# Reciprocal square roots for the key/value layer norm and the last chunk of the second layer norm: starting value moved from Vector to Pool as a power, with one Newton step left on Vector

A Trainium2 kernel in raw Bass, reviewed for correctness before it was run.

## The reference

~~~python
import numpy as np
import jax
import jax.numpy as jnp
def _softmax(x, axis=-1):
    return jax.nn.softmax(x, axis=axis)
def _gelu(x):
    return jax.nn.gelu(x, approximate=True)
def _silu(x):
    return jax.nn.silu(x)
def _sigmoid(x):
    return jax.nn.sigmoid(x)
def _layernorm(x, axis=-1, eps=1e-05):
    m = jnp.mean(x, axis=axis, keepdims=True)
    v = jnp.var(x, axis=axis, keepdims=True)
    return (x - m) / jnp.sqrt(v + eps)
def _scatter_add(tgt, idx, src, axis=0):
    return tgt.at[idx].add(src)
def _segment_sum(src, seg, n):
    return jax.ops.segment_sum(src, seg, n)
kernel_name = 'mk_gps_d1_gnn_r32_d725ef'
def setup_inputs(seed: int=0):
    np.random.seed(seed)
    _w = jnp.asarray
    def _rec_inputs():
        import jax
        import jax.numpy as jnp
        _gk = jax.random.key(seed)
        x = 0.0001755 + 0.9998 * jax.random.normal(jax.random.fold_in(_gk, 1), (3125, 256), jnp.float32)
        src = jax.random.randint(jax.random.fold_in(_gk, 2), (50000,), 0, 3125, jnp.int32)
        dst = jnp.minimum((3125 * jax.random.uniform(jax.random.fold_in(_gk, 3), (50000,)) ** 2.0).astype(jnp.int32), 99999)
        _o = jnp.argsort(dst, stable=True)
        src = src[_o]
        dst = dst[_o]
        edge_attr_64 = jax.random.uniform(jax.random.fold_in(_gk, 11), (50000, 64), jnp.float32, 0.0, 1)
        return (x, src, dst, edge_attr_64)
    x, src, dst, edge_attr_64 = _rec_inputs()
    def _L0_gnn_setup():
        import jax, jax.numpy as jnp
        import numpy as np
        N, E, HID, NRBF = (10000, 10000, 256, 64)
        key = jax.random.key(seed)
        ks = jax.random.split(key, 12)
        def lin(k, fin, fout):
            bound = 1.0 / np.sqrt(fin)
            kw, kb = jax.random.split(k)
            W = jax.random.uniform(kw, (fin, fout), jnp.float32, -bound, bound)
            b = jax.random.uniform(kb, (fout,), jnp.float32, -bound, bound)
            return (W, b)
        W1, b1 = lin(ks[0], NRBF, HID)
        W2, b2 = lin(ks[1], HID, HID)
        U1, c1 = lin(ks[2], 2 * HID, HID)
        U2, c2 = lin(ks[3], HID, HID)
        h = jax.random.normal(ks[4], (N, HID), jnp.float32)
        edge_index = jax.random.randint(ks[5], (2, E), 0, N, jnp.int64)
        rbf = jax.random.uniform(ks[6], (E, NRBF), jnp.float32)
        return {'h': h, 'edge_index': edge_index, 'rbf': rbf, 'W1': W1, 'b1': b1, 'W2': W2, 'b2': b2, 'U1': U1, 'c1': c1, 'U2': U2, 'c2': c2}
    _L0_gnn_all = _L0_gnn_setup()
    _L0_gnn_in = {k: v for k, v in _L0_gnn_all.items() if k in ('W1', 'b1', 'W2', 'b2', 'U1', 'c1', 'U2', 'c2')}
    del _L0_gnn_all
    def _L0_mix_setup():
        import jax, jax.numpy as jnp
        import numpy as np
        import math
        EMBED = 256
        HEADS = 4
        HEAD_DIM = EMBED // HEADS
        OUT_DIM = 256
        LN_EPS = 1e-05
        def _qkv_init(key):
            spread = math.sqrt(3.0 / EMBED)
            gain, delta = (0.01, 0.01)
            w = jax.random.uniform(key, (EMBED, EMBED), minval=-spread, maxval=spread) * gain
            return w + delta * jnp.eye(EMBED, dtype=w.dtype)
        def _layer_norm(x, g, b):
            mu = jnp.mean(x, axis=-1, keepdims=True)
            var = jnp.mean(jnp.square(x - mu), axis=-1, keepdims=True)
            return (x - mu) * jax.lax.rsqrt(var + LN_EPS) * g + b
        def _split_heads(x, B, S):
            return x.reshape(B, S, HEADS, HEAD_DIM).transpose(0, 2, 1, 3)
        key = jax.random.key(seed)
        ks = jax.random.split(key, 6)
        seq = jax.random.normal(ks[0], (4, 256, EMBED), dtype=jnp.float32)
        wq = _qkv_init(ks[1])
        wk = _qkv_init(ks[2])
        wv = _qkv_init(ks[3])
        bound = 1.0 / math.sqrt(EMBED)
        wo = jax.random.uniform(ks[4], (OUT_DIM, EMBED), minval=-bound, maxval=bound)
        bo = jax.random.uniform(ks[5], (OUT_DIM,), minval=-bound, maxval=bound)
        ln_k_g = jnp.ones((HEAD_DIM,), jnp.float32)
        ln_k_b = jnp.zeros((HEAD_DIM,), jnp.float32)
        ln_v_g = jnp.ones((HEAD_DIM,), jnp.float32)
        ln_v_b = jnp.zeros((HEAD_DIM,), jnp.float32)
        return {'seq': seq, 'wq': wq, 'wk': wk, 'wv': wv, 'wo': wo, 'bo': bo, 'ln_k_g': ln_k_g, 'ln_k_b': ln_k_b, 'ln_v_g': ln_v_g, 'ln_v_b': ln_v_b}
    _L0_mix_all = _L0_mix_setup()
    _L0_mix_in = {k: v for k, v in _L0_mix_all.items() if k in ('wq', 'wk', 'wv', 'wo', 'bo', 'ln_k_g', 'ln_k_b', 'ln_v_g', 'ln_v_b')}
    del _L0_mix_all
    def _L0_ffn_setup():
        import jax, jax.numpy as jnp
        import numpy as np
        D_MODEL = 256
        N_EXPERTS = 16
        HIDDEN = 512
        SCALE = 0.02
        key = jax.random.key(seed)
        ks = jax.random.split(key, 5)
        x = jax.random.normal(ks[0], (4, 256, D_MODEL), dtype=jnp.float32)
        gate_w = jax.random.normal(ks[1], (D_MODEL, N_EXPERTS), dtype=jnp.float32) * SCALE
        gate_b = jnp.zeros((N_EXPERTS,), dtype=jnp.float32)
        w1 = jax.random.normal(ks[2], (N_EXPERTS, D_MODEL, HIDDEN), dtype=jnp.float32) * SCALE
        w2 = jax.random.normal(ks[3], (N_EXPERTS, D_MODEL, HIDDEN), dtype=jnp.float32) * SCALE
        w3 = jax.random.normal(ks[4], (N_EXPERTS, HIDDEN, D_MODEL), dtype=jnp.float32) * SCALE
        return {'x': x, 'gate_w': gate_w, 'gate_b': gate_b, 'w1': w1, 'w2': w2, 'w3': w3}
    _L0_ffn_all = _L0_ffn_setup()
    _L0_ffn_in = {k: v for k, v in _L0_ffn_all.items() if k in ('gate_w', 'gate_b', 'w1', 'w2', 'w3')}
    del _L0_ffn_all
    return {'x': x, 'src': src, 'dst': dst, 'edge_attr_64': edge_attr_64, 'L0_gnn_W1': _L0_gnn_in['W1'], 'L0_gnn_b1': _L0_gnn_in['b1'], 'L0_gnn_W2': _L0_gnn_in['W2'], 'L0_gnn_b2': _L0_gnn_in['b2'], 'L0_gnn_U1': _L0_gnn_in['U1'], 'L0_gnn_c1': _L0_gnn_in['c1'], 'L0_gnn_U2': _L0_gnn_in['U2'], 'L0_gnn_c2': _L0_gnn_in['c2'], 'L0_mix_wq': _L0_mix_in['wq'], 'L0_mix_wk': _L0_mix_in['wk'], 'L0_mix_wv': _L0_mix_in['wv'], 'L0_mix_wo': _L0_mix_in['wo'], 'L0_mix_bo': _L0_mix_in['bo'], 'L0_mix_ln_k_g': _L0_mix_in['ln_k_g'], 'L0_mix_ln_k_b': _L0_mix_in['ln_k_b'], 'L0_mix_ln_v_g': _L0_mix_in['ln_v_g'], 'L0_mix_ln_v_b': _L0_mix_in['ln_v_b'], 'L0_ffn_gate_w': _L0_ffn_in['gate_w'], 'L0_ffn_gate_b': _L0_ffn_in['gate_b'], 'L0_ffn_w1': _L0_ffn_in['w1'], 'L0_ffn_w2': _L0_ffn_in['w2'], 'L0_ffn_w3': _L0_ffn_in['w3']}
def reference(x, src, dst, edge_attr_64, L0_gnn_W1, L0_gnn_b1, L0_gnn_W2, L0_gnn_b2, L0_gnn_U1, L0_gnn_c1, L0_gnn_U2, L0_gnn_c2, L0_mix_wq, L0_mix_wk, L0_mix_wv, L0_mix_wo, L0_mix_bo, L0_mix_ln_k_g, L0_mix_ln_k_b, L0_mix_ln_v_g, L0_mix_ln_v_b, L0_ffn_gate_w, L0_ffn_gate_b, L0_ffn_w1, L0_ffn_w2, L0_ffn_w3):
    import jax
    import jax.numpy as jnp
    def _L0_gnn_ref(h, edge_index, rbf, W1, b1, W2, b2, U1, c1, U2, c2):
        import jax, jax.numpy as jnp
        import numpy as np
        N, E, HID, NRBF = (10000, 10000, 256, 64)
        src, dst = (edge_index[0], edge_index[1])
        gate = jax.nn.sigmoid(jax.nn.silu(rbf @ W1 + b1) @ W2 + b2)
        msg = gate * h[src]
        aggr = jax.ops.segment_sum(msg, dst, num_segments=h.shape[0])
        upd = jax.nn.silu(jnp.concatenate([h, aggr], axis=-1) @ U1 + c1) @ U2 + c2
        return h + upd
    def _L0_mix_ref(seq, wq, wk, wv, wo, bo, ln_k_g, ln_k_b, ln_v_g, ln_v_b):
        import jax, jax.numpy as jnp
        import numpy as np
        import math
        EMBED = 256
        HEADS = 4
        HEAD_DIM = EMBED // HEADS
        OUT_DIM = 256
        LN_EPS = 1e-05
        def _qkv_init(key):
            spread = math.sqrt(3.0 / EMBED)
            gain, delta = (0.01, 0.01)
            w = jax.random.uniform(key, (EMBED, EMBED), minval=-spread, maxval=spread) * gain
            return w + delta * jnp.eye(EMBED, dtype=w.dtype)
        def _layer_norm(x, g, b):
            mu = jnp.mean(x, axis=-1, keepdims=True)
            var = jnp.mean(jnp.square(x - mu), axis=-1, keepdims=True)
            return (x - mu) * jax.lax.rsqrt(var + LN_EPS) * g + b
        def _split_heads(x, B, S):
            return x.reshape(B, S, HEADS, HEAD_DIM).transpose(0, 2, 1, 3)
        B, S, _ = seq.shape
        q = _split_heads(seq @ wq.T, B, S)
        k = _split_heads(seq @ wk.T, B, S)
        v = _split_heads(seq @ wv.T, B, S)
        k = _layer_norm(k, ln_k_g, ln_k_b)
        v = _layer_norm(v, ln_v_g, ln_v_b)
        kv = jnp.einsum('bhsd,bhse->bhde', k, v) / S
        ga = jnp.einsum('bhsd,bhde->bhse', q, kv)
        ga = ga.transpose(0, 2, 1, 3).reshape(B, S, EMBED)
        return ga @ wo.T + bo
    def _L0_ffn_ref(x, gate_w, gate_b, w1, w2, w3):
        import jax, jax.numpy as jnp
        import numpy as np
        D_MODEL = 256
        N_EXPERTS = 16
        HIDDEN = 512
        SCALE = 0.02
        n_experts = w1.shape[0]
        logits = jnp.einsum('bsd,de->bse', x, gate_w) + gate_b
        probs = jax.nn.softmax(logits, axis=-1)
        top_probs, top_idx = jax.lax.top_k(probs, 2)
        top_probs = top_probs / jnp.sum(top_probs, axis=-1, keepdims=True)
        dispatch = jnp.sum(jax.nn.one_hot(top_idx, n_experts, dtype=x.dtype) * top_probs[..., None], axis=-2)
        h1 = jnp.einsum('bsd,edh->bseh', x, w1)
        h2 = jnp.einsum('bsd,edh->bseh', x, w2)
        hidden = jax.nn.silu(h1) * h2
        expert_out = jnp.einsum('bseh,eho->bseo', hidden, w3)
        return jnp.einsum('bseo,bse->bso', expert_out, dispatch)
    edge_index = jnp.stack([src, dst])
    xn = _layernorm(x, axis=-1)
    x = x + _L0_gnn_ref(xn, edge_index, edge_attr_64, L0_gnn_W1, L0_gnn_b1, L0_gnn_W2, L0_gnn_b2, L0_gnn_U1, L0_gnn_c1, L0_gnn_U2, L0_gnn_c2) + _L0_mix_ref(xn[None], L0_mix_wq, L0_mix_wk, L0_mix_wv, L0_mix_wo, L0_mix_bo, L0_mix_ln_k_g, L0_mix_ln_k_b, L0_mix_ln_v_g, L0_mix_ln_v_b)[0]
    x = x + _L0_ffn_ref(_layernorm(x, axis=-1)[None], L0_ffn_gate_w, L0_ffn_gate_b, L0_ffn_w1, L0_ffn_w2, L0_ffn_w3)[0]
    return x
_drawn_inputs = setup_inputs
def setup_inputs(seed=0):
    import zlib
    import numpy as np
    out = dict(_drawn_inputs(seed))
    spreads = {'L0_mix_ln_k_g': (1.0, 0.6),
     'L0_mix_ln_k_b': (0.0, 0.8),
     'L0_mix_ln_v_g': (1.0, 0.6),
     'L0_mix_ln_v_b': (0.0, 0.8),
     'L0_ffn_gate_b': (0.0, 0.8)}
    factors = {'edge_attr_64': 8.0,
     'L0_gnn_W1': 7.81,
     'L0_gnn_b1': 8.0,
     'L0_gnn_W2': 7.594,
     'L0_gnn_b2': 27.245,
     'L0_gnn_c1': 8.0,
     'L0_gnn_c2': 3.126,
     'L0_mix_wq': 8.0,
     'L0_mix_wk': 8.0,
     'L0_mix_wv': 8.0,
     'L0_mix_wo': 8.0,
     'L0_mix_bo': 3.091,
     'L0_ffn_gate_w': 7.388,
     'L0_ffn_w1': 6.792,
     'L0_ffn_w2': 6.72,
     'L0_ffn_w3': 6.709}
    for name, (base, spread) in spreads.items():
        noise = np.random.default_rng([zlib.crc32(name.encode()), seed]).standard_normal(out[name].shape)
        drawn = base * np.exp(spread * noise) if base else spread * noise
        out[name] = jnp.asarray(drawn.astype(out[name].dtype))
    for name, factor in factors.items():
        out[name] = (out[name] * factor).astype(out[name].dtype)
    return out
~~~

## The kernel before

This version passed the check below.

Parts that the change does not touch are left out, as marked.

~~~python
import concourse.bass as bass
import concourse.mybir as mybir
from contextlib import ExitStack
f32 = mybir.dt.float32
f32r = mybir.dt.float32r
bf16 = mybir.dt.bfloat16
i32 = mybir.dt.int32
ALU = mybir.AluOpType
ACT = mybir.ActivationFunctionType
X = mybir.AxisListType.X
P = 128
N, D, E, RB = 3125, 256, 50000, 64
DC = D // P
NT = -(-N // P)
NP = NT * P
LAST = N - (NT - 1) * P
EG = 512
ET = EG // P
NG = -(-E // EG)
EP = NG * EG
W = 96
FW = 2 * W
NW = -(-NP // FW)
AW = NW * FW
FAR = 1 << 20
HEADS, HD = 4, 64
NX, HF = 16, 512
HC = HF // P
SB = 256
CHUNKS = ((0, 6), (6, 12), (12, 16), (16, 20), (20, NT))
NB = -(-NT // 2)
XN2AT = {3: (0, 2), 4: (2, 4), 5: (4, 6), 6: (6, 8), 7: (8, 10), 8: (10, 12), 9: (12, 14), 10: (14, 18), 11: (18, 20)}
RCUT = (0, 6, 12, NT)
XN2B = 4
TCUT = (0, 6, 12, 18, NT)
NTC = len(TCUT) - 1
TAILB = (6, 7, 0, 1)
RBANK = (2, 3, 4)
XCUT = (0, 2, 4, 10, 16, NT - 1)
KLAG = 9
KVCUT = (0, 6, 12, 18, 22, NT)
XB = 4
HB = 4
CAPB = (2 * N - NX) // SB + NX
CAPB += CAPB % 2
LOWP = (2 * N - 1) // (2 * SB)
NS = CAPB * SB // P
PARTS = ((0, 0), (0, 1), (1, 0))
EPS = 1e-5
MAGIC = 1597463007.0
def nothing():
    pass
def ds(start, size):
    return bass.ds(start, size)
def in_pairs(eng, n, body, peeled=False):
    if peeled:
        body(0, 0, 0)
# ... lines 58 to 72 left out
def gps_layer(nc, x_d, src_d, dst_d, first_d, rbf_d, W1_d, b1_d, W2_d, b2_d, U1_d, c1_d, U2_d, c2_d,
              wq_d, wkvT_d, woT_d, bo_d, kg_d, kb_d, vg_d, vb_d, gw_d, gb_d, w1_d, w2_d, w3_d, out_d):
    xn_d = nc.dram_tensor("xn_rows", (NP, D), f32).ap()
    XW = D + 2
    xn2_d = nc.dram_tensor("xn2_rows", (NP, XW), f32).ap()
    ctx = ExitStack()
    with ctx:
        def sb(name, shape, dt=f32):
            return ctx.enter_context(nc.sbuf_tensor(name, shape, dt))
        def sem(name):
            return ctx.enter_context(nc.semaphore(name))
# ... lines 84 to 109 left out
        mv = sb("mv", [P, NT, 2])
        rstd = sb("rstd", [P, NT])
        v_a = sb("v_a", [P, NT * 8])
        v_b = sb("v_b", [P, NT * 8])
        v_c = sb("v_c", [P, NT * 8])
        ssq = sb("ssq", [P, NT * 8])
        kvr = sb("kvr", [P, NT * 8])
        v_p = sb("v_p", [P, DC * 8])
        M = wkv[:, :, 0:D]
        big = sb("big", [P, NT * 2 * D])
        def part(mem, at, *shape):
            size = 1
            for n in shape:
                size *= n
            ap = mem[:, at:at + size]
            if len(shape) == 3:
                return ap.rearrange("p (a b c) -> p a b c", a=shape[0], b=shape[1])
            return ap if len(shape) == 1 else ap.rearrange("p (a b) -> p a b", a=shape[0])
        kvc = part(big, 0, NT, 2 * D)
        agg = part(big, 0, DC, AW)
        EV = DC * AW
        th = [part(big, EV + ET * D * i, ET, D) for i in range(2)]
        hgx = sb("hgx", [P, 2 * ET * D])
        r_v, r_u, r_w = (part(hgx, 1536 + 64 * i, 48) for i in range(3))
        xn = [sb(f"xn{i}", [P, D])[:, :] for i in range(2)] + [part(hgx, 512 + D * i, D) for i in range(2)]
        hg = [part(big, EV + ET * D * (2 + i), ET, D) for i in range(2)] + \
# ... lines 136 to 142 left out
        U1s = [part(fr, 6656 + 1024 * k, 2 * DC, D) for k in range(2)]
        UMs = [part(fr, 8704 + 1024 * k, 2 * DC, D) for k in range(2)]
        xns = [[part(fr, 512 * (2 * i + k), DC, 2 * P) for k in range(2)] for i in range(2)]
        ags = [[part(fr, 2048 + 512 * (2 * i + k), DC, 2 * P) for k in range(2)] for i in range(2)]
        sts = [[part(fr, (4096, 10752)[i] + 512 * k, DC, 2 * P) for k in range(2)] for i in range(2)]
        ws = [[part(fr, 1024 * (2 * r + k), 4, D) for k in range(2)] for r in range(3)]
        xTs = [[part(fr, 6144 + 512 * (2 * i + k), DC, SB) for k in range(2)] for i in range(2)]
        hids = [[part(fr, 8192 + HC * SB * (2 * i + k), HC, SB) for k in range(2)] for i in range(2)]
        srcs = sb("srcs", [P, NG * ET], i32)
        dstf = sb("dstf", [P, NG * ET])
        rel = sb("rel", [P, NG * ET])
        dsti = rel[:, :].bitcast(i32)
        basef = sb("basef", [P, NG])
        basei = sb("basei", [P, NG], i32)
        left_p = sb("left_p", [P, 1])
        flag = sb("flag", [P, 1], i32)
        rbf = [sb(f"rbf{i}", [P, EG]) for i in range(2)]
        cover = rbf[1][:, 0:NG * ET]
        below = rbf[0][:, 0:NG * ET]
        h1f = sb("h1f", [P, DC, EG])
        oh = [sb(f"oh{i}", [P, ET, FW]) for i in range(2)]
        idx = [sb(f"idx{i}", [P, ET], i32) for i in range(2)]
        sq = [h1f[:, i, :] for i in range(2)]
        oflat = [oh[i][:, :, :].rearrange("p s w -> p (s w)") for i in range(2)]
        xt2 = [oflat[i % 2][:, i // 2 * D:(i // 2 + 1) * D].rearrange("p (c q) -> p c q", c=DC) for i in range(4)]
        khs = [oflat[i][:, 0:2 * (P + 2)].rearrange("p (j c) -> p j c", j=2) for i in range(2)]
        vhs = [oflat[i][:, 2 * (P + 2):2 * (P + 2) + D] for i in range(2)]
        hflat = h1f[:, :, :].rearrange("p c e -> p (c e)")
        MX = EV + ET * D * 5
        kvt = part(big, MX, DC, P)
        kv_t = part(big, MX + 256, DC, P)
        kv_r = part(big, MX + 512, DC, P)
        A1 = part(big, MX + 512, DC, D)
        kv_s = v_b[:, 0:DC]
        sst = [part(hflat, 512 * i, DC, 2 * P) for i in range(2)]
        lg = part(big, EV, NT, NX)
        ohk = part(big, EV + 400, NT, 2, NX)
        t_b = part(big, EV + 1200, NT, 2, NX)
        me, cu = ([part(big, EV + 2000 + 448 * k + NX * (a + r), NX, b - a + 1)
                   for r, (a, b) in enumerate(zip(RCUT, RCUT[1:]))] for k in range(2))
        mask = [part(big, EV + 2896 + 112 * min(r, 1) * 1, NX, b - a + 1)
                for r, (a, b) in enumerate(((0, 6), (12, NT)))]
        t_a = part(big, EV + 3232, 8, NX)
        tcmp = part(big, EV + 3360, CAPB, NX)
# ... lines 187 to 190 left out
        texp_f = part(big, EV + 4112, CAPB)
        rank = part(big, EV + 4160, NT, 2).bitcast(i32)
        slo = part(big, EV + 4224, NT, 2).bitcast(i32)
        shi = part(big, EV + 4288, NT, 2).bitcast(i32)
        hsel = part(big, EV + 4352, NT, 2)
        hif = part(big, EV + 4416, NT, 2)
# ... lines 197 to 199 left out
        tB = [marks(mem, at, (b - a) * 2 * NS).rearrange("p (n v w) -> p n v w", v=2, w=NS)
              for (mem, at), a, b in zip(((flat3(U1), 0), (flat3(h1f), 0), (flat3(wkv), 0), (big, EV + 4608)),
                                         TCUT, TCUT[1:])]
        tE = [marks(mem, at, (b - a) * NS).rearrange("p (n w) -> p n w", w=NS)
              for (mem, at), a, b in zip(((rbf[0], 0), (rbf[1], 0), (big, EV + 5728), (oflat[1], 0)), TCUT, TCUT[1:])]
        c_i = sb("c_i", [P, NX], i32)
        texp = sb("texp", [P, CAPB], i32)
        lastp = sb("lastp", [P, 1], i32)
        wts = part(hgx, 64, NT, 2)
        exw = part(hgx, 128 + 3 * NS, NT)
        tab = part(hgx, 128, NS).bitcast(i32)
        dest = part(hgx, 128 + NS, NS).bitcast(i32)
        wslot = part(hgx, 128 + 2 * NS, NS)
        tf = [part(big, EV + 128 * i, NS) for i in range(2)]
        kth = part(big, EV + 256, NS, 2)
        w_own = part(hgx, 8, 2, 2)
        sloti = [part(big, EV + 448 + 96 * i, NS).bitcast(i32) for i in range(3)]
        upto = wq[:, 0, 0:P]
        wst = [[part(big, 1024 * (2 * r + i), 4, D) for i in range(2)] for r in range(3)]
# ... lines 219 to 224 left out
        ps = ctx.enter_context(nc.psum_tensor("ps", [P, 8, 512], f32))
        s_par = sem("params_in")
        s_wkv = sem("wkv_in")
        s_cen = sem("wkv_centred")
        s_x = [sem(f"x_in{i}") for i in range(len(XCUT))]
        s_cb = sem("node_biases_in")
        s_edge = sem("edge_tables_in")
        s_src = sem("src_in")
        s_const = sem("constants_made")
        s_pc = sem("pool_steps")
        s_xpad = sem("x_padding_zeroed")
        s_dve = sem("vector_steps")
        s_wsum = sem("wkv_heads_summed")
        s_left = sem("uncovered_marked")
        s_xn = sem("xn_made")
        s_xnst = [sem(f"xn_stored{i}") for i in range(XB)]
        s_tp = sem("xn_transposed")
        s_xt = sem("xt_copied")
        s_kv = sem("kv_projected")
        s_kvd = sem("kv_drained")
        s_sq = sem("squares_summed")
        s_kvr = sem("kv_rstd_made")
        s_kh = sem("k_scaled")
        s_vh = sem("v_scaled")
        s_khp = sem("kv_summed")
        s_mx = sem("mix_products")
        s_mv = sem("mix_vector")
        s_rbf = [sem(f"rbf_in{i}") for i in range(2)]
        s_whi = sem("edge_weights_high")
        s_wlow = sem("edge_weights_low")
        s_rhi = sem("rbf_high")
        s_rlo = sem("rbf_low")
        s_hhi = sem("edge_hidden_high")
        s_hlo = sem("edge_hidden_low")
        s_w1 = sem("edge_w1_done")
        s_silu = sem("edge_silu_done")
        s_w2 = sem("edge_w2_done")
        s_zb = sem("edge_bias_added")
# ... lines 263 to 328 left out
        NPAR = 21
        @block.sync
        def _(sp):
# ... lines 332 to 337 left out
            sp.dma_start(dsti, dst_d).then_inc(s_edge, 16)
            sp.dma_start(basei[:, :], first_d.to_broadcast([P, NG])).then_inc(s_edge, 16)
            sp.dma_start(srcs[:, :], src_d).then_inc(s_src, 16)
            params = [
# ... lines 342 to 375 left out
            for v in range(NB):
                for t in range(*XN2AT.get(v, (0, 0))):
                    store_xn2(t)
                for t0, end in CHUNKS:
                    if (end - 1) // 2 == v:
# ... lines 381 to 384 left out
                        if end == NT:
                            sp.dma_start(out_d[full * P:N, :], x[0:LAST, full, :]).then_inc(s_acc, 16)
            for t in range(*CHUNKS[-1]):
                store_xn2(t)
            sp.wait_ge(s_wt, 1)
            sp.dma_start(xn2_d[:, D:XW].rearrange("(t p) k -> p t k", p=P), wts).then_inc(s_wst, 16)
            sp.wait_ge(s_texp, 1)
            def load_w(i, p, first=False):
                e = sp.value_load(texp[0:1, ds(i, 1)], min_val=0, max_val=NX - 1)
                for r in range(3):
                    if not first:
                        sp.wait_ge(s_wlo[r], i - 1)
                    if r < 2:
                        for m, w_d in enumerate((w1_d, w2_d)):
                            sp.dma_start(wst[r][p][:, 2 * m:2 * m + 2, :],
                                         w_d[ds(e, 1), :, r * SB:(r + 1) * SB].rearrange("e (c p) h -> p (e c) h", p=P))\
# ... lines 401 to 417 left out
        def _(pool):
            made = [0]
            def link(ins):
                made[0] += 1
                ins.then_inc(s_pc, 1)
                pool.wait_ge(s_pc, made[0])
            pool.memset(x[:, NT - 1, :], 0.0).then_inc(s_xpad, 1)
            link(pool.memset(ident[:, :], 0.0))
            link(pool.affine_select(out=ident[:, :], in_=ident[:, :], compare_op=ALU.not_equal, fill=1.0,
                                    base=0, pattern=[[-1, P]], channel_multiplier=1))
            link(pool.memset(ones[:, :], 1.0))
            link(pool.affine_select(out=before[:, :], in_=ones[:, :], compare_op=ALU.is_gt, fill=0.0,
                                    base=0, pattern=[[1, P]], channel_multiplier=-1))
            link(pool.iota(iota[:, :], [[1, FW]], base=0, channel_multiplier=0,
                           allow_small_or_imprecise_dtypes=True))
            link(pool.iota(tile_of[:, :, :], [[1, NT], [0, 2]], base=0, channel_multiplier=0,
                           allow_small_or_imprecise_dtypes=True))
            link(pool.iota(row_of[:, :], [[1, 2]], base=1, channel_multiplier=2,
                           allow_small_or_imprecise_dtypes=True))
            link(pool.affine_select(out=valid[:, :], in_=ones[:, 0:1], compare_op=ALU.is_gt, fill=0.0,
                                    base=LAST, pattern=[[0, 1]], channel_multiplier=-1))
            for p in range(2):
                link(pool.memset(khs[p][:, :, P:P + 2], 1.0))
            link(pool.iota(spare[:, :], [[0, CAPB], [P, SB // P]], base=NP, channel_multiplier=1,
                           allow_small_or_imprecise_dtypes=True))
            pool.sem_inc(s_const, 1)
            def low(halves, of):
                return pool.tensor_tensor(halves[1], of, halves[0].bitcast(f32), ALU.subtract)
            def add_biases(t):
                pool.wait_ge(s_xn, t + 1)
                pool.tensor_tensor(x[:, t, :], x[:, t, :], cb[:, 0, :], ALU.add).then_inc(s_xcb, 1)
            def scale_v(t):
                pool.wait_ge(s_kvr, t + 1)
                pool.wait_ge(s_khp, t + 1)
                pool.tensor_tensor(vhs[t % 2].rearrange("p (h d) -> p h d", d=HD),
                                   kvc[:, t, D:2 * D].rearrange("p (h d) -> p h d", d=HD),
                                   kvr[:, t * 8 + 4:t * 8 + 8].unsqueeze(2).to_broadcast([P, 4, HD]), ALU.mult)\
                    .then_inc(s_vh, 1)
            def centre_wkv():
                pool.wait_ge(s_wsum, 1)
                heads = wkv[:, :, :].rearrange("p c (h d) -> p (c h) d", d=HD)
                link(pool.tensor_scalar(v_p[:, :], v_p[:, :], 1.0 / HD, None, ALU.mult))
                pool.tensor_tensor(heads, heads, v_p[:, :].unsqueeze(2).to_broadcast([P, DC * 8, HD]), ALU.subtract)\
                    .then_inc(s_cen, 1)
            def edge_tables():
# ... lines 463 to 465 left out
                link(pool.tensor_copy(basef[:, :], basei[:, :]))
                link(pool.tensor_scalar(basef[:, :], basef[:, :], 0.0, float(AW - W), ALU.max, ALU.min))
                pool.tensor_copy(basei[:, :], basef[:, :])
                link(pool.tensor_tensor(g(rel[:, :]), g(dstf[:, :]),
                                        basef[:, :].unsqueeze(2).to_broadcast([P, NG, ET]), ALU.subtract))
                pool.tensor_scalar(cover, rel[:, :], 0.0, None, ALU.is_ge)
                link(pool.tensor_scalar(below, rel[:, :], float(W), None, ALU.is_lt))
                link(pool.tensor_tensor(cover, cover, below, ALU.mult))
            def edges_left():
                link(pool.tensor_scalar(dstf[:, :], dstf[:, :], 1.0, None, ALU.add))
                link(pool.tensor_tensor(cover, dstf[:, :], cover, ALU.mult))
                link(pool.tensor_tensor(dstf[:, :], dstf[:, :], cover, ALU.subtract))
                link(pool.tensor_scalar(dstf[:, :], dstf[:, :], -1.0, None, ALU.add))
                pool.tensor_scalar(cover, dstf[:, :], 0.0, None, ALU.is_ge)
                link(pool.tensor_scalar(below, dstf[:, :], float(N), None, ALU.is_lt))
                pool.tensor_tensor(cover, cover, below, ALU.mult).then_inc(s_left, 1)
            centre_wkv()
            pool.wait_ge(s_cb, 32)
            link(pool.tensor_tensor(cb[:, 0, :], cb[:, 0, :], cb[:, 1, :], ALU.add))
            edge_tables()
            edges_left()
            for t in range(NT):
                scale_v(t)
                add_biases(t)
            for p in range(XB):
                pool.wait_ge(s_xnst[p], 16 * ((NT + XB - 1 - p) // XB))
            pool.wait_ge(s_src, 16)
            def edges(n0):
                for i in range(NG):
                    pool.wait_ge(s_msg, n0 + max(i + 1, HB))
                    if type(n0) is not int:
                        pool.sem_inc(s_turn, 1)
                    for s in range(ET):
                        col = i * ET + s
                        pool.indirect_dma_start(hg[i % HB][:, s, :], None, xn_d[:, :],
                                                bass.IndirectOffsetOnAxis(srcs[:, col:col + 1], 0))\
                            .then_inc(s_hg[i % HB], 16)
            pool.wait_ge(s_kh, NT)
# ... lines 504 to 509 left out
            def node_low(v, q, n=2):
                for k, (halves, src) in enumerate(((xns[q], xnT), (ags[q], agg))):
                    pool.wait_ge(s_nhi, v * 2 + k + 1)
                    last = low([h[:, :, 0:n * P] for h in halves], src[:, :, ds(v * 2 * P, n * P)])
# ... lines 514 to 521 left out
                    low((xns, ags)[k][q], (xnT, agg)[k][:, :, q * 2 * P:(q + 1) * 2 * P])\
                        .then_inc((s_nxl, s_nlo)[k], 1)
            silu_low(0, 0)
            node_low(2, 0)
            with pool.Fori(0, NB // 2 - 2) as j:
                silu_low(j * 2 + 1, 1)
                node_low(j * 2 + 3, 1)
                silu_low(j * 2 + 2, 0)
                node_low(j * 2 + 4, 0)
            silu_low(NB - 4, 1)
            node_low(NB - 2, 1)
            silu_low(NB - 3, 0)
            node_low(NB - 1, 0, 1)
            silu_low(NB - 2, 1)
            silu_low(NB - 1, 0, 1)
            for p in range(XN2B):
                pool.wait_ge(s_xn2st[p], 16 * ((NT + XN2B - 1 - p) // XN2B))
            pool.wait_ge(s_wst, 16)
            pool.wait_ge(s_tabi, 1)
            def gather_slots(i, p):
                pool.wait_ge(s_xsp, i + 1)
                pool.wait_ge(s_wsl, i + 1)
                if type(i) is int and i < 4:
                    at = tab[:, 2 * i:2 * i + 2]
                    pool.sem_inc(s_sidx, 1)
                else:
                    at = idx[p][:, 0:2]
                    pool.tensor_copy(at, tab[:, ds(i * 2, 2)]).then_inc(s_sidx, 1)
                    pool.wait_ge(s_tabi, 1)
                    pool.wait_ge(s_sidx, i + 1)
                for s in range(2):
                    pool.indirect_dma_start(xs[p][:, s, :], None, xn2_d[:, :],
                                            bass.IndirectOffsetOnAxis(at[:, s:s + 1], 0)).then_inc(s_xs[p], 16)
            def scatter_slots(i, jp, p):
# ... lines 556 to 563 left out
                for s in range(2):
                    pool.indirect_dma_start(out_d[:, :], bass.IndirectOffsetOnAxis(idx[p][:, 2 + s:3 + s], 0),
                                            ys[p][:, s, :], None, bounds_check=N - 1, oob_is_err=False,
                                            compute_op=ALU.add).then_inc(s_yst[p], 16)
            pool.sem_inc(s_didx, 2)
# ... lines 569 to 571 left out
            end = last_pair(pool, lastp)
            pool.wait_ge(s_acc, 16 * (len(CHUNKS) + 1))
            gather_slots(4, 0)
            scatter_slots(0, 0, 0)
# ... lines 576 to 587 left out
        def _(act):
# ... lines 589 to 698 left out
            def xn2(t):
                act.wait_ge(s_rs, next(k for k in range(len(CHUNKS)) if CHUNKS[k][1] > t) + 1)
                if t >= XN2B:
                    act.wait_ge(s_xn2st[t % XN2B], t // XN2B * 16)
                    act.wait_ge(s_tp2, t - XN2B + 3)
                act.activation(xn[t % XN2B], x[:, t, :], ACT.Identity, scale=rstd[:, t:t + 1], bias=nmr[:, t:t + 1])                    .then_inc(s_xn2, 1)
            act.sem_inc(s_lgc, 2)
            act.wait_ge(s_w1, 2 * NG + 4)
# ... lines 707 to 755 left out
            act.sem_inc(s_y, 2)
            def w_high(r, i, j, p, first=False):
                act.wait_ge(s_win[r][p], (j + 1) * (32 if r < 2 else 16))
                if not first:
# ... lines 760 to 781 left out
            def w3_high(i, j, p):
                act.wait_ge(s_win[2][p], (j + 1) * 16)
                act.wait_ge(s_h, i * 4 + 10)
                act.copy(ws[0][0], wst[2][p]).then_inc(s_wh[2], 1)
            def block_steps(i, j, p, jn, last=False):
                silu_g(i, 0)
                if not last:
# ... lines 789 to 791 left out
                if last:
# ... lines 793 to 795 left out
                    copy_y(i - 1, jn - 1, 1 - p)
                    return
                w_high(2, i, j, p, first=(type(i) is int and i == 0))
                if not (type(i) is int and i == 0):
# ... lines 800 to 819 left out
            copy_y(end * 2 + 1, end, 1)
        @block.vector
        def _(dve):
            made = [0]
            def link(ins):
                made[0] = made[0] + 1
                ins.then_inc(s_dve, 1)
                dve.wait_ge(s_dve, made[0])
            def rsqrt(y, v, a, b):
                link(dve.tensor_scalar(a.bitcast(i32), v.bitcast(i32), 1, None, ALU.arith_shift_right))
                link(dve.tensor_scalar(y.bitcast(i32), a.bitcast(i32), -1.0, MAGIC, ALU.mult, ALU.add))
                for _ in range(3):
                    link(dve.tensor_tensor(a, y, y, ALU.mult))
                    link(dve.scalar_tensor_tensor(b, a, -0.5, v, ALU.mult, ALU.mult))
                    link(dve.scalar_tensor_tensor(y, b, 1.5, y, ALU.add, ALU.mult))
            def layer_stats(t, n):
                q = slice(t, t + n)
                v = v_c[:, 0:n]
                link(dve.tensor_scalar(v, mv[:, q, 1], EPS, None, ALU.add))
                rsqrt(rstd[:, q], v, v_a[:, 0:n], v_b[:, 0:n])
            def stats(t):
                return dve.bn_stats(st6[:, t, :], x[:, t, :])
            def moments(t):
                return dve.bn_aggr(mv[:, t, :], st6[:, t, :])
            def make_xn(t, nb, ready, stored, used):
                if t >= nb:
                    dve.wait_ge(stored[t % nb], t // nb * 16)
                    dve.wait_ge(used, t - nb + 3)
                dve.tensor_scalar(xn[t % nb], x[:, t, :], mv[:, t, 0:1], rstd[:, t:t + 1],
                                  ALU.subtract, ALU.mult).then_inc(ready, 1)
            def sum_sq(t, p):
                dve.wait_ge(s_kvd, t + 3)
                dve.tensor_reduce(ssq[:, t * 8:t * 8 + 8], sq[p].rearrange("p (h d) -> p h d", d=HD), X, ALU.add)\
                    .then_inc(s_sq, 1)
            def kv_batch(k):
                a, b = KVCUT[k], KVCUT[k + 1]
                return a, b, kvr[:, a * 8:b * 8], r_v[:, 0:(b - a) * 8], r_u[:, 0:(b - a) * 8], r_w[:, 0:(b - a) * 8]
            def kv_seed(k):
                a, b, y, v, u, w = kv_batch(k)
                dve.wait_ge(s_sq, b + 2)
                link(dve.tensor_scalar(v, ssq[:, a * 8:b * 8], EPS, None, ALU.add))
                link(dve.tensor_scalar(u.bitcast(i32), v.bitcast(i32), 1, None, ALU.arith_shift_right))
                link(dve.tensor_scalar(y.bitcast(i32), u.bitcast(i32), -1.0, MAGIC, ALU.mult, ALU.add))
            def kv_step(k, i):
                a, b, y, v, u, w = kv_batch(k)
                link(dve.tensor_tensor(u, y, y, ALU.mult))
                link(dve.scalar_tensor_tensor(w, u, -0.5, v, ALU.mult, ALU.mult))
                link(dve.scalar_tensor_tensor(y, w, 1.5, y, ALU.add, ALU.mult))
                if i == 2:
                    dve.sem_inc(s_kvr, b - a)
            def scale_k(t, p):
                dve.wait_ge(s_kvr, t + 1)
                dve.wait_ge(s_khp, t + 1)
                dve.tensor_tensor(khs[p][:, :, 0:P].rearrange("p j (h d) -> p j h d", d=HD),
                                  kvc[:, t, 0:D].rearrange("p (j h d) -> p j h d", j=2, d=HD),
                                  kvr[:, t * 8:t * 8 + 4].rearrange("p (j h) -> p j h", j=2).unsqueeze(3)
                                  .to_broadcast([P, 2, 2, HD]), ALU.mult).then_inc(s_kh, 1)
            def rbf_low(n0, i, p):
                dve.wait_ge(s_rhi, n0 + i + 1)
                q = slice(RB, P)
                dve.tensor_tensor(rbs[p][q, :], rbf[p][q, :], rbs[p][q, :].bitcast(f32), ALU.subtract)\
                    .then_inc(s_rlo, 1)
            def h1_low(n0, i, p):
                dve.wait_ge(s_hhi, n0 + i + 1)
                dve.tensor_tensor(h1s[p][1], h1f[:, :, :], h1s[p][0].bitcast(f32), ALU.subtract).then_inc(s_hlo, 1)
# ... lines 885 to 891 left out
            def get_x(t):
                if t in XCUT:
                    dve.wait_ge(s_x[XCUT.index(t)], 16)
                return stats(t)
            for t in range(4):
                last = get_x(t)
# ... lines 898 to 903 left out
            link(last)
            layer_stats(0, 4)
            for t in range(3):
                make_xn(t, XB, s_xn, s_xnst, s_tp)
# ... lines 908 to 916 left out
                    last = moments(u)
                link(last)
            for t in range(NT + KLAG):
                if t + 3 < NT:
                    if t + 3 == 4:
                        layer_stats(4, 6)
                    if t + 3 == 10:
                        layer_stats(10, NT - 10)
                    make_xn(t + 3, XB, s_xn, s_xnst, s_tp)
                if t == 0:
                    rows(4, 10)
                if 2 <= t < NT + 2:
                    sum_sq(t - 2, t % 2)
                if t >= 5 and t - 1 in KVCUT:
                    kv_seed(KVCUT.index(t - 1) - 1)
                for i in range(3):
                    if t - 1 - i in KVCUT[1:]:
                        kv_step(KVCUT.index(t - 1 - i) - 1, i)
                if t >= KLAG:
                    scale_k(t - KLAG, (t - KLAG) % 2)
                if 1 <= t < 7:
                    rows(10 + 5 * (t - 1) // 2, 10 + 5 * t // 2)
                if t == 14:
                    dve.wait_ge(s_left, 1)
                    dve.tensor_reduce(left_p[:, :], cover, X, ALU.add).then_inc(s_cov, 1)
                if t == 19:
                    dve.wait_ge(s_cov, 2)
                    dve.tensor_copy(flag[:, :], ps[:, 7, 0:1]).then_inc(s_flag, 1)
                if t == NT + 3:
                    weights_low()
                if t == NT + 5:
                    rbf_low(0, 0, 0)
                    rbf_low(0, 1, 1)
            h1_low(0, 0, 0)
            def mix_kv():
# ... lines 952 to 954 left out
                dve.wait_ge(s_mx, 1)
                both = lambda ap: ap.unsqueeze(1).to_broadcast([P, DC, P])
                dve.tensor_copy(kv_s, ps[:, 4:6, P:P + 1].rearrange("p c n -> p (c n)"))
                dve.tensor_tensor(kv_t, ps[:, 4:6, 0:P], both(kgb[:, 0, :]), ALU.mult)
# ... lines 959 to 989 left out
            def edges(n0, w0, w_n, base, rel_t, mix=(nothing, nothing, nothing)):
                def bias(i, p):
                    dve.wait_ge(s_w2, (n0 + i) * 2 + 6)
                    dve.tensor_tensor(th[p].rearrange("p (b s) d -> p b (s d)", b=2), ps[:, 2 + 4 * p:4 + 4 * p, :],
                                      b2bc[:, :, :].rearrange("p s d -> p (s d)").unsqueeze(1)
                                      .to_broadcast([P, 2, 2 * D]), ALU.add).then_inc(s_zb, 2)
                def onehot(i, p):
                    dve.wait_ge(s_sc, n0 + i + 1)
# ... lines 998 to 1098 left out
            def picked(r):
# ... lines 1100 to 1104 left out
                link(dve.tensor_tensor(t_b[:, a:b, :, :], ohk[:, a:b, :, :],
                                       of.unsqueeze(2).to_broadcast([P, n, 2, NX]), ALU.mult))
                dve.sem_inc(s_rk, 1)
            def ranks(r):
# ... lines 1109 to 1111 left out
                link(dve.tensor_scalar(slo[:, a:b, :], rank[:, a:b, :], P - 1, None, ALU.bitwise_and))
                link(dve.tensor_scalar(shi[:, a:b, :], rank[:, a:b, :], 7, None, ALU.arith_shift_right))
            def low_marks(c):
                a, b = TCUT[c], TCUT[c + 1]
                shape = [P, b - a, P]
                for k in range(2):
                    last = dve.tensor_tensor(tA[k][:, a:b, :], iota[:, 0:P].unsqueeze(1).to_broadcast(shape),
                                             slo[:, a:b, k].unsqueeze(2).to_broadcast(shape), ALU.is_equal)
                last.then_inc(s_lo, 1)
            dve.tensor_scalar(upto, before[:, :], -1.0, None, ALU.add)
            for m in mask:
                link(dve.memset(m, 1.0))
                link(dve.memset(m[:, :, 0], 0.0))
            for v in range(NB):
                n = min(2, NT - 2 * v)
                x1(v, v % 2, n)
                if v == 10:
                    picked(0)
                dve.wait_ge(s_x1, v + 3)
                for k in range(n):
                    last = stats(2 * v + k)
                link(last)
                for t0, end in CHUNKS:
                    if (end - 1) // 2 == v:
                        for t in range(t0, end):
                            last = moments(t)
                        link(last)
                        layer_stats(t0, end - t0)
                        link(dve.scalar_tensor_tensor(nmr[:, t0:end], mv[:, t0:end, 0], -1.0, rstd[:, t0:end],
                                                      ALU.mult, ALU.mult))
                        dve.sem_inc(s_rs, 1)
                if v == 7:
                    top(0, 6, 0)
                if v == 8:
                    top(0, 6, 1)
                    count(0)
                if v == 9:
                    top(6, 12, 0)
                if v == 10:
                    ranks(0)
                    top(6, 12, 1)
                if v == 11:
                    count(1)
# ... lines 1155 to 1163 left out
            dve.wait_ge(s_ex, 1)
            link(dve.tensor_scalar(v_a[:, 0:NT], exw[:, :], 1.0, None, ALU.add))
            link(dve.reciprocal(wts[:, :, 0], v_a[:, 0:NT]))
            link(dve.tensor_tensor(wts[:, :, 1], wts[:, :, 0], exw[:, :], ALU.mult))
            dve.sem_inc(s_wt, 1)
            dve.wait_ge(s_cnt, 2)
            link(dve.tensor_scalar(c_i[:, :], ps[:, RBANK[2], D + 13 * NX:D + 14 * NX], float(SB - 1), None, ALU.add))
            link(dve.tensor_scalar(c_i[:, :], c_i[:, :], SB.bit_length() - 1, None, ALU.arith_shift_right))
            link(dve.tensor_copy(c_e, c_i[:, :]))
            link(dve.tensor_tensor_scan(cend, ones[:, 0:NX], c_e, 0.0, ALU.mult, ALU.add))
            link(dve.tensor_tensor(off, cend, c_e, ALU.subtract))
            def experts(a, b):
                shape = [P, b - a, NX]
                link(dve.tensor_tensor(tcmp[:, a:b, :], cend.unsqueeze(1).to_broadcast(shape),
                                       iota[:, a:b].unsqueeze(2).to_broadcast(shape), ALU.is_le))
                link(dve.tensor_reduce(texp_f[:, a:b], tcmp[:, a:b, :], X, ALU.add))
                link(dve.tensor_scalar(texp[:, a:b], texp_f[:, a:b], float(NX - 1), None, ALU.min))
                dve.sem_inc(s_texp, 1)
            def places(a, b):
                n = 2 * (b - a)
                each = lambda ap: ap[:, a:b, :, :].rearrange("p t k e -> p (t k) e")
                link(dve.tensor_tensor(each(t_b), each(ohk), off.unsqueeze(1).to_broadcast([P, n, NX]), ALU.mult))
                link(dve.tensor_reduce(hsel[:, a:b, :], t_b[:, a:b, :, :], X, ALU.add))
                link(dve.scalar_tensor_tensor(hif[:, a:b, :], hsel[:, a:b, :], float(SB // P), shi[:, a:b, :],
                                              ALU.mult, ALU.add))
            def over(ap, c, shape):
                return ap[:, TCUT[c]:TCUT[c + 1], :].rearrange("p t k -> p (t k)").unsqueeze(2).to_broadcast(shape)
            def high_marks(c):
# ... lines 1192 to 1195 left out
                if c == NTC - 1:
                    dve.tensor_tensor(tB[c][:, :, 0, :], tE[c], over(tile_of, c, shape), ALU.mult).then_inc(s_hot, 1)
            places(0, 12)
            high_marks(0)
# ... lines 1200 to 1246 left out
            def hidden_low(i, p, q):
                dve.wait_ge(s_hdh, i * 2 + q + 1)
                h = slice(2 * q, 2 * q + 2)
                dve.tensor_tensor(hids[p][1][:, h, :], hidf[q], hids[p][0][:, h, :].bitcast(f32), ALU.subtract)\
                    .then_inc(s_hdl, 1)
            def block_steps(i, p, last=False):
                hidden(i, p, 0)
                if not last:
# ... lines 1255 to 1280 left out
        def _(pe):
# ... lines 1282 to 1302 left out
            pe.sem_inc(s_khp, 2)
            def sum_kv(t, p, start=False, stop=False):
                pe.wait_ge(s_kh, t + 1)
                pe.wait_ge(s_vh, t + 1)
# ... lines 1307 to 1407 left out
            pe.wait_ge(s_ulo, 4)
            def node_u1(v, q, first=False):
                if not first:
                    pe.wait_ge(s_nlo, v + 1)
# ... lines 1412 to 1500 left out
            def place(c):
                pe.wait_ge(s_lo, next(k for k in range(len(TCUT)) if TCUT[k] >= TCUT[c + 1]))
                pe.wait_ge(s_rows, c + 1)
                if c == NTC - 1:
# ... lines 1505 to 1570 left out
def kernel(x, src, dst, edge_attr_64, L0_gnn_W1, L0_gnn_b1, L0_gnn_W2, L0_gnn_b2, L0_gnn_U1, L0_gnn_c1,
# ... lines 1572 to 1581 left out
    arrays = {
# ... lines 1583 to 1586 left out
        "rbf": np.tile(rbf.reshape(NG, EG, RB).transpose(0, 2, 1), (1, P // RB, 1)),
# ... lines 1588 to 1597 left out
    args = [nc.dram_tensor(k, v.shape, mybir.dt.from_np(v.dtype), kind="ExternalInput").ap()
            for k, v in arrays.items()]
    out = nc.dram_tensor("out", (N, D), f32, kind="ExternalOutput").ap()
# ... lines 1601 to 1604 left out
~~~

## The change

The layer norms of keys and values, and the last chunk of the second row norm, need 1/sqrt(variance + eps). Instead of a bit-trick seed and three Newton steps, all as linked Vector instructions, Pool computes `v ** -0.5` with a `tensor_tensor` against a broadcast tile of -0.5, and Vector refines the result with a single Newton step. Two semaphores, `s_var` and `s_root`, hand the variances to Pool and the roots back. The aim is to shorten the chain of dependent small Vector instructions in the key/value loop and before the expert routing.

~~~diff
--- before.py
+++ after.py
@@ -154,8 +154,9 @@
         dsti = rel[:, :].bitcast(i32)
         basef = sb("basef", [P, NG])
         basei = sb("basei", [P, NG], i32)
         left_p = sb("left_p", [P, 1])
+        minus_half = sb("minus_half", [P, 1])
         flag = sb("flag", [P, 1], i32)
         rbf = [sb(f"rbf{i}", [P, EG]) for i in range(2)]
         cover = rbf[1][:, 0:NG * ET]
         below = rbf[0][:, 0:NG * ET]
@@ -243,8 +244,10 @@
         s_kv = sem("kv_projected")
         s_kvd = sem("kv_drained")
         s_sq = sem("squares_summed")
         s_kvr = sem("kv_rstd_made")
+        s_var = sem("variances_made")
+        s_root = sem("roots_guessed")
         s_kh = sem("k_scaled")
         s_vh = sem("v_scaled")
         s_khp = sem("kv_summed")
         s_mx = sem("mix_products")
@@ -429,8 +432,9 @@
             link(pool.affine_select(out=before[:, :], in_=ones[:, :], compare_op=ALU.is_gt, fill=0.0,
                                     base=0, pattern=[[1, P]], channel_multiplier=-1))
             link(pool.iota(iota[:, :], [[1, FW]], base=0, channel_multiplier=0,
                            allow_small_or_imprecise_dtypes=True))
+            pool.memset(minus_half[:, :], -0.5)
             link(pool.iota(tile_of[:, :, :], [[1, NT], [0, 2]], base=0, channel_multiplier=0,
                            allow_small_or_imprecise_dtypes=True))
             link(pool.iota(row_of[:, :], [[1, 2]], base=1, channel_multiplier=2,
                            allow_small_or_imprecise_dtypes=True))
@@ -442,8 +446,11 @@
                            allow_small_or_imprecise_dtypes=True))
             pool.sem_inc(s_const, 1)
             def low(halves, of):
                 return pool.tensor_tensor(halves[1], of, halves[0].bitcast(f32), ALU.subtract)
+            def guess(k, y, v):
+                pool.wait_ge(s_var, k + 1)
+                pool.tensor_tensor(y, v, minus_half[:, 0:1].to_broadcast(list(v.shape)), ALU.pow).then_inc(s_root, 1)
             def add_biases(t):
                 pool.wait_ge(s_xn, t + 1)
                 pool.tensor_tensor(x[:, t, :], x[:, t, :], cb[:, 0, :], ALU.add).then_inc(s_xcb, 1)
             def scale_v(t):
@@ -484,8 +491,11 @@
             link(pool.tensor_tensor(cb[:, 0, :], cb[:, 0, :], cb[:, 1, :], ALU.add))
             edge_tables()
             edges_left()
             for t in range(NT):
+                for k, (a, b) in enumerate(zip(KVCUT, KVCUT[1:])):
+                    if t == max(b + 1 - KLAG, 0):
+                        guess(k, kvr[:, a * 8:b * 8], r_v[:, 0:(b - a) * 8])
                 scale_v(t)
                 add_biases(t)
             for p in range(XB):
                 pool.wait_ge(s_xnst[p], 16 * ((NT + XB - 1 - p) // XB))
@@ -533,8 +543,9 @@
             silu_low(NB - 3, 0)
             node_low(NB - 1, 0, 1)
             silu_low(NB - 2, 1)
             silu_low(NB - 1, 0, 1)
+            guess(len(KVCUT) - 1, rstd[:, CHUNKS[-1][0]:NT], v_c[:, 0:NT - CHUNKS[-1][0]])
             for p in range(XN2B):
                 pool.wait_ge(s_xn2st[p], 16 * ((NT + XN2B - 1 - p) // XN2B))
             pool.wait_ge(s_wst, 16)
             pool.wait_ge(s_tabi, 1)
@@ -831,12 +842,20 @@
                 for _ in range(3):
                     link(dve.tensor_tensor(a, y, y, ALU.mult))
                     link(dve.scalar_tensor_tensor(b, a, -0.5, v, ALU.mult, ALU.mult))
                     link(dve.scalar_tensor_tensor(y, b, 1.5, y, ALU.add, ALU.mult))
-            def layer_stats(t, n):
+            def layer_stats(t, n, last=False):
                 q = slice(t, t + n)
                 v = v_c[:, 0:n]
                 link(dve.tensor_scalar(v, mv[:, q, 1], EPS, None, ALU.add))
+                if last:
+                    y, a, b = rstd[:, q], v_a[:, 0:n], v_b[:, 0:n]
+                    dve.sem_inc(s_var, 1)
+                    dve.wait_ge(s_root, len(KVCUT))
+                    link(dve.tensor_tensor(a, y, y, ALU.mult))
+                    link(dve.scalar_tensor_tensor(b, a, -0.5, v, ALU.mult, ALU.mult))
+                    link(dve.scalar_tensor_tensor(y, b, 1.5, y, ALU.add, ALU.mult))
+                    return
                 rsqrt(rstd[:, q], v, v_a[:, 0:n], v_b[:, 0:n])
             def stats(t):
                 return dve.bn_stats(st6[:, t, :], x[:, t, :])
             def moments(t):
@@ -857,17 +876,16 @@
             def kv_seed(k):
                 a, b, y, v, u, w = kv_batch(k)
                 dve.wait_ge(s_sq, b + 2)
                 link(dve.tensor_scalar(v, ssq[:, a * 8:b * 8], EPS, None, ALU.add))
-                link(dve.tensor_scalar(u.bitcast(i32), v.bitcast(i32), 1, None, ALU.arith_shift_right))
-                link(dve.tensor_scalar(y.bitcast(i32), u.bitcast(i32), -1.0, MAGIC, ALU.mult, ALU.add))
-            def kv_step(k, i):
+                dve.sem_inc(s_var, 1)
+            def kv_step(k):
                 a, b, y, v, u, w = kv_batch(k)
+                dve.wait_ge(s_root, k + 1)
                 link(dve.tensor_tensor(u, y, y, ALU.mult))
                 link(dve.scalar_tensor_tensor(w, u, -0.5, v, ALU.mult, ALU.mult))
                 link(dve.scalar_tensor_tensor(y, w, 1.5, y, ALU.add, ALU.mult))
-                if i == 2:
-                    dve.sem_inc(s_kvr, b - a)
+                dve.sem_inc(s_kvr, b - a)
             def scale_k(t, p):
                 dve.wait_ge(s_kvr, t + 1)
                 dve.wait_ge(s_khp, t + 1)
                 dve.tensor_tensor(khs[p][:, :, 0:P].rearrange("p j (h d) -> p j h d", d=HD),
@@ -928,11 +946,10 @@
                 if 2 <= t < NT + 2:
                     sum_sq(t - 2, t % 2)
                 if t >= 5 and t - 1 in KVCUT:
                     kv_seed(KVCUT.index(t - 1) - 1)
-                for i in range(3):
-                    if t - 1 - i in KVCUT[1:]:
-                        kv_step(KVCUT.index(t - 1 - i) - 1, i)
+                if t - 2 in KVCUT[1:]:
+                    kv_step(KVCUT.index(t - 2) - 1)
                 if t >= KLAG:
                     scale_k(t - KLAG, (t - KLAG) % 2)
                 if 1 <= t < 7:
                     rows(10 + 5 * (t - 1) // 2, 10 + 5 * t // 2)
@@ -1135,9 +1152,9 @@
                     if (end - 1) // 2 == v:
                         for t in range(t0, end):
                             last = moments(t)
                         link(last)
-                        layer_stats(t0, end - t0)
+                        layer_stats(t0, end - t0, end == NT)
                         link(dve.scalar_tensor_tensor(nmr[:, t0:end], mv[:, t0:end, 0], -1.0, rstd[:, t0:end],
                                                       ALU.mult, ALU.mult))
                         dve.sem_inc(s_rs, 1)
                 if v == 7:
~~~

## The check

The check is the build for the chip, then a run in the instruction-level simulator with its race detector on. The run must end, and the outputs must be finite and agree with the reference within bounds. The ways it can end:

A. it passes
B. a data race: two accesses to the same memory (SBUF, PSUM or DRAM) that nothing orders, a PSUM bank conflict among them
C. a semaphore race: a wait that different increments can meet, or an increment or clear that is not ordered with a wait and can change what the wait sees
D. deadlock or hang: instructions wait on each other for ever, whether the build finds the cycle, the simulator stops, or the run times out
E. NaN or inf turns up in an output or on the way
F. wrong values: finite, but they differ from the reference by more than the check allows
G. a read of memory that was never written or still holds another tile's data, or an access out of bounds
H. the build refuses the kernel: no space, an operand or instruction that the hardware rules do not allow, or a check of the builder such as low-precision accumulation
I. the chip stops the program with an error

## The review, before the run

**Deadlock between Pool and Vector (main risk).** With `NT` = 25, `KLAG` = 9 and `KVCUT` = (0, 6, 12, 18, 22, 25), `if t == max(b + 1 - KLAG, 0)` places guesses 0 to 4 before `scale_v(0)`, `scale_v(4)`, `scale_v(10)`, `scale_v(14)` and `scale_v(17)`.

- Vector runs `kv_seed(k)` at t = b+1: 7, 13, 19, 23, 26. It runs `kv_step(k)` at t = b+2: 8, 14, 20, 24, 27.
- The first `scale_k` of each batch is at t = 9, 15, 21, 27, 31, always after its step. No `scale_v` reaches a batch before that batch's guess.
- While Pool waits in guess k > 0, the first thing it withholds is `scale_v(b-8)`, which `sum_kv(b-8)` on the tensor engine needs.
- `sum_kv(b-8)` also needs `scale_k(b-8)`, which Vector issues at t = b+1, after `kv_seed(k)`. In the passing version, all that `kv_seed(k)` needs from the tensor engine therefore came before `sum_kv(b-8)`.
- To reach the guess, Pool needs `scale_v(b-9)`, so `s_khp` >= b-8. With `pe.sem_inc(s_khp, 2)` that is `sum_kv(b-10)`. Vector's `scale_k(b-8)` at t = b+1 already waits for that same product, so `kv_step` at b+2 can be served.
- Example k = 3: Pool stops before `scale_v(14)` and Vector seeds at t = 23. The latest earlier Vector wait on `s_khp`, `scale_k(13)`, needs `sum_kv(11)`, and so only `scale_v(11)`.
- Guess 0 now makes Vector wait at t = 8 for Pool's edge tables. The visible part of these needs no later Vector result; their hidden opening lines are presumably DMA waits.

**Counts.** `s_var` gets five increments from `kv_seed` and one from the last `layer_stats`. Pool waits for 1 to 6, the last as `guess(len(KVCUT) - 1, ...)`, k = 5. `s_root` gets six, and Vector waits for k+1 and finally `len(KVCUT)` = 6. Each semaphore has one producer, and each increment follows the return signal of the previous round. `s_kvr` still rises by `b - a`, 25 in total.

**Shared buffers.**
- `r_v` is written in `kv_seed` under `link`, then signalled. Pool reads it and `kv_step` reads it. The next seed follows `dve.wait_ge(s_root, k + 1)`, so it cannot overwrite a value Pool still reads. Gathers into `hgx` are issued after Pool has waited for `s_kvr` = 25.
- `kvr` is written by Pool under `s_root`, refined by Vector, and published by `s_kvr`. Batches are disjoint columns.
- `rstd[:, 20:25]` is written by Pool after `s_var` = 6, which follows Vector's early `make_xn` reads. ScalarE reads these columns only after `s_rs` reaches 5, and its concurrent reads for earlier tiles are other columns.
- `v_c[:, 0:5]` is next written only after Vector's wait on `s_root`.
- `minus_half` has an unlinked memset, followed by linked Pool instructions that are waited for. The same pattern already passed with `cover`: an unlinked `tensor_scalar`, a linked `below`, then a read of `cover`.

**Last chunk.** `end == NT` holds only at v = 12. Pool's guess 5 comes after `silu_low(NB - 1, 0, 1)`, work that precedes the final `x1`, and before the second-norm store waits and gathers. Vector is not waiting for anything Pool does later.

**Shapes.** The broadcast `[P, 1]` becomes `[P, 48]`, `[P, 32]`, `[P, 24]` or `[P, 5]`, matching `v` and `y`, all fp32 in SBUF. Operand order gives v to the power -0.5.

**Numerics.** `v` is at least about 1e-5, also on zero padding rows, so the power is finite, about 316 at most. One Newton step turns a relative error e into about 1.5e². Even a guess good to 1e-3 ends near 1.5e-6.

**Space.** The change adds one 4-byte column and two semaphores. SBUF looks tightly packed and its full allocation is not visible.

**Least trusted place.** `ALU.pow` in a Pool `tensor_tensor`: nothing else in the visible code uses this operator, and no page consulted confirms the build accepts it there. The operands stay in SBUF, where Pool may read.

A 85%, B 2%, C 1%, D 3%, E 1%, F 2%, G 0.5%, H 5%, I 0.5%

Forecast: A

## The result

The version passed the check. It also gave the right result on a Trainium2 chip.

## An earlier try

An earlier version of this change deadlocked:

~~~text
DeadlockException: Deadlock detected!
simulate(): machine quiescent with 11 timeline(s) still parked — deadlock:
  core 0 I-10962: parked on SemWait { wait: SyncWait { sync_type: semaphore, id: 131, ant_name: Some("k_scaled"), wait_mode: sem_ge_imm, wait_value: Some(16), wait_reg: None }, receive_overhead_ns: 12 }
  core 0 I-17114: parked on SemWait { wait: SyncWait { sync_type: semaphore, id: 141, ant_name: Some("rbf_low"), wait_mode: sem_ge_reg, wait_value: None, wait_reg: Some("SP_tmp_150") }, receive_overhead_ns: 0 }
  core 0 I-4095: parked on SemWait { wait: SyncWait { sync_type: semaphore, id: 127, ant_name: Some("squares_summed"), wait_mode: sem_ge_imm, wait_value: Some(27), wait_reg: None }, receive_overhead_ns: 4 }
  core 0 I-576: parked on SemWait { wait: SyncWait { sync_type: semaphore, id: 133, ant_name: Some("kv_summed"), wait_mode: sem_ge_imm, wait_value: Some(18), wait_reg: None }, receive_overhead_ns: 35 }
  core 0 I-578: parked on DeviceAcquire { device: Engine { engine: Pool, component: WAIT_STAGE }, role: OTHER, parts: DeviceParts { mask: 65535, mode: 0 } }
[cut]
~~~

From that version to this one:

~~~diff
--- before.py
+++ after.py
@@ -486,22 +486,21 @@
                 pool.tensor_scalar(cover, dstf[:, :], 0.0, None, ALU.is_ge)
                 link(pool.tensor_scalar(below, dstf[:, :], float(N), None, ALU.is_lt))
                 pool.tensor_tensor(cover, cover, below, ALU.mult).then_inc(s_left, 1)
             centre_wkv()
             pool.wait_ge(s_cb, 32)
             link(pool.tensor_tensor(cb[:, 0, :], cb[:, 0, :], cb[:, 1, :], ALU.add))
             edge_tables()
             edges_left()
             for t in range(NT):
-                if t in KVCUT:
-                    k = KVCUT.index(t)
-                    n = (KVCUT[k + 1] - t) * 8
-                    guess(k, kvr[:, t * 8:t * 8 + n], r_v[:, 0:n])
+                for k, (a, b) in enumerate(zip(KVCUT, KVCUT[1:])):
+                    if t == max(b + 1 - KLAG, 0):
+                        guess(k, kvr[:, a * 8:b * 8], r_v[:, 0:(b - a) * 8])
                 scale_v(t)
                 add_biases(t)
             for p in range(XB):
                 pool.wait_ge(s_xnst[p], 16 * ((NT + XB - 1 - p) // XB))
             pool.wait_ge(s_src, 16)
             def edges(n0):
                 for i in range(NG):
                     pool.wait_ge(s_msg, n0 + max(i + 1, HB))
                     if type(n0) is not int:
~~~

## Why

**Where Pool waits for each guess.** The riskiest choice is the place of `guess(k, ...)` in Pool's loop, and the earlier try settles that it matters. The diff between the two versions changes only that place. Vector's side is the same in both: `kv_seed(k)` in trip b+1, `kv_step(k)` in trip b+2, `scale_k(t - KLAG, ...)` last of the three within a trip.

**The earlier deadlock.** There `guess(3)` stood before `scale_v(18)`, since `KVCUT[3]` is 18.

- Pool: `scale_v(17)` comes before `guess(3)`. It waits for `s_khp` >= 18. After the initial `pe.sem_inc(s_khp, 2)` that means sixteen products, the last being `sum_kv(15)`. The log shows this wait, `kv_summed` at 18.
- Tensor engine: `sum_kv(15)` waits for `s_kh` >= 16, which is `scale_k(15)`. The log shows `k_scaled` at 16.
- Vector: `scale_k(15)` is issued in trip 24. In that same trip, and before it, `kv_step(3)` waits for `s_root` >= 4.
- That fourth increment is `guess(3)`, behind `scale_v(17)` on Pool. The ring is closed.

Vector's own line is in the part of the log that is cut, so its position is inferred from code order. The parked wait for `squares_summed` at 27 cannot be Vector in `kv_seed(4)`, because trip 26 lies beyond the missing `scale_k(15)`. Its owner is not shown.

**Why the new place holds.** Let p be the Pool trip before which the guess stands. To reach it Pool needs `scale_v(p-1)`, so `sum_kv(p-3)`, so `scale_k(p-3)`, which Vector issues in trip p+6. That trip must come before b+2, so p may be at most b-5. Nor may p exceed a, since `scale_v(a)` waits for the batch's own `s_kvr`; for the six-tile batches this is the tighter limit, b-6.

With `max(b + 1 - KLAG, 0)`, p is b-8, or 0 for the first batch. The old p = a gave b-6 for the three six-tile batches, but b-4 for 18..22 and b-3 for 22..25.

There is also a limit on the early side. Before `kv_seed(k)`, Vector has issued `scale_k(b-9)` in trip b, which needs `sum_kv(b-11)` and so `scale_v(b-11)`. A guess at b-11 or earlier would withhold it. Neither b-5 nor b-11 was run, and tensor-engine lines left out could narrow the range.

**Handover of data.** `kv_seed` writes `v` through `link`, which waits for completion, and only then runs `dve.sem_inc(s_var, 1)`. Without that wait, a bare increment would not show that the variance had landed (not run). The way back is safe because `.then_inc(s_root, 1)` sits on the power instruction itself. The next `kv_seed` follows the previous `kv_step`, so `r_v` is free again.

**Counts.** Pool waits for `s_var` at 1 to 6 and Vector for `s_root` at 1 to 6. Each semaphore gets six increments, the sixth from the last chunk. `s_kvr` still rises by `b - a` per batch.

**Values.** One Newton step leaves roughly 1.5e² of a relative error e. `v` has `EPS` added, so the power stays finite. The check and the chip both gave the right result.

**Not settled.** No error of `ALU.pow` alone is printed, so whether the remaining step is needed is open. No timing is shown either.

## On a chip

A simulator pass leaves open how accurately the chip's Pool evaluates `ALU.pow`; the reported Trainium2 run with the right result shows that it was accurate enough, with the Newton step, for these inputs, though no separate error is shown. The unlinked `pool.memset(minus_half[:, :], -0.5)` is read only on its own partitions, and the Trainium skill's GPSIMD page says that each core serves its own sixteen partitions, and states the stale-read hazard for partitions that another core wrote.

## The review in hindsight

The forecast was right. The deciding step was to place both engines' instructions by trip: "`sum_kv(b-8)` also needs `scale_k(b-8)`" on Vector, and "To reach the guess, Pool needs `scale_v(b-9)`". That second comparison is exactly the one the earlier try fails, where `scale_v(17)` needs a `scale_k(15)` that stands behind `kv_step(3)`.

There is one slip in the arithmetic. The review says that `s_khp` >= b-8 "is `sum_kv(b-10)`" and that `scale_k(b-8)` waits "for that same product". After two initial increments, b-8 stands for b-10 products, the last being `sum_kv(b-11)`; `scale_k(b-8)` waits for `sum_kv(b-10)`. The review's own example, `scale_k(13)` needing `sum_kv(11)`, counts correctly. The slip understates the margin, so the conclusion stands.

The review showed that b-8 works but not the range around it. A bound on how late the guess may stand would have shown that a guess before the batch's first tile is too late for the four-tile and three-tile batches.

## What to carry to other kernels

When a step of one engine's chain moves to another engine, its place in the second engine's program order becomes part of the dependency graph. Work out the latest place, where instructions ahead of it still do not need the result, and the earliest, where nothing it holds back is needed to produce its input. Do this for every batch width: here the earlier try's rule, the guess before the batch's first tile, closes no ring by this count for batches of six and closes one for the batch of four. Count semaphore values with their initial increments before naming the tile that they stand for.
